# A change to a kernel

A Trainium2 kernel in raw Bass. Each change is traced through the code before it is run; then its result is given, and at the end why.

## The inputs

From the reference program:

~~~python
kernel_name = 'mk_dlrm_tower_d1_rec_r8_6a1820'
~~~

The reference program's inputs, by name, type and shape:

~~~text
dense_ctx: float32 [512, 16]
ids: int32 [512, 32]
tbl_0: float32 [125000, 32]
tbl_1: float32 [12500, 32]
tbl_2: float32 [125000, 32]
tbl_3: float32 [12500, 32]
tbl_4: float32 [125000, 32]
tbl_5: float32 [1000, 32]
tbl_6: float32 [1000, 32]
tbl_7: float32 [12500, 32]
tbl_8: float32 [1250, 32]
tbl_9: float32 [125000, 32]
tbl_10: float32 [1250, 32]
tbl_11: float32 [1250, 32]
tbl_12: float32 [1250, 32]
tbl_13: float32 [1000, 32]
tbl_14: float32 [125000, 32]
tbl_15: float32 [1250, 32]
tbl_16: float32 [125000, 32]
tbl_17: float32 [125000, 32]
tbl_18: float32 [1250, 32]
tbl_19: float32 [12500, 32]
tbl_20: float32 [1000, 32]
tbl_21: float32 [1250, 32]
tbl_22: float32 [1250, 32]
tbl_23: float32 [12500, 32]
tbl_24: float32 [12500, 32]
tbl_25: float32 [1250, 32]
tbl_26: float32 [1000, 32]
tbl_27: float32 [1000, 32]
tbl_28: float32 [12500, 32]
tbl_29: float32 [1000, 32]
tbl_30: float32 [1250, 32]
tbl_31: float32 [1000, 32]
W_top1: float32 [272, 512]
b_top1: float32 [512]
W_top2: float32 [512, 256]
b_top2: float32 [256]
W_top3: float32 [256, 1]
L0_rec_filter_0: float32 [1, 1024, 128]
L0_rec_filter_1: float32 [1, 4096, 128]
~~~

## The kernel

This version passes the check below.

~~~python
from contextlib import ExitStack
import concourse.bass as bass
from concourse import mybir
FIELDS, DIM, BATCH = 32, 32, 512
MAPS = 128
QUARTERS = 128 // FIELDS
ROWS = BATCH // QUARTERS
TILES = 4
CHUNKS = ROWS // TILES
COLS = TILES * 128
RUN = TILES * DIM
SHIFTS = 4
GROUPS = 4
SPLIT = 2
WHOLE = GROUPS - SPLIT
BANK = 512
X_REST = 3 + 1
HEADS = BANK // MAPS
BANKS = FIELDS // HEADS
ORDER = ["ADAADADA", "ADADADAD"] * (TILES // 2)
A_BANKS, D_BANKS = ([order.count(who) for order in ORDER] for who in "AD")
A_BEFORE, D_BEFORE = ([sum(banks[:i]) for i in range(TILES + 1)] for banks in (A_BANKS, D_BANKS))
A_CHUNK, D_CHUNK = A_BEFORE[TILES], D_BEFORE[TILES]
DRING, ARING = 4, 2
SEL_WIDE = 2 * 128 - QUARTERS
CTX, TOP1, TOP2 = 16, 512, 256
T1, T2 = TOP1 // 128, TOP2 // 128
W_PIECES = BANKS
W_EARLY = 6
W_PIECE = FIELDS * MAPS // W_PIECES
HALVES = [banks * HEADS // 2 for banks in A_BANKS]
FOLDS = {8: [(slice(0, 4), slice(4, 8)), (slice(0, 2), slice(2, 4))],
         10: [(slice(0, 5), slice(5, 10)), (slice(0, 2), slice(2, 4)), (slice(0, 1), slice(4, 5))]}
WARM_UPS = 14
HOLD_UPS = 8
TOP_PEEL = 4
LEAD = 3
def dlrm_tower(nc, table, ids, dense, w0a, w0b, w0c, w1, wt1, bt1, wt2, bt2, wt3, select, identity, out):
    fp32, f32r, i32 = mybir.dt.float32, mybir.dt.float32r, mybir.dt.int32
    ALU = mybir.AluOpType
    ACT = mybir.ActivationFunctionType
    AX = mybir.AxisListType
    with ExitStack() as ctx:
        def sb(name, shape, dt=fp32):
            return ctx.enter_context(nc.sbuf_tensor(name, shape, dt))
        def sem(name):
            return ctx.enter_context(nc.semaphore(name))
        x_rows = nc.dram_tensor("x_rows", (2, 2 * FIELDS, COLS), fp32, kind="Internal").ap()
        raw_ids = sb("raw_ids", [128, ROWS + 1], i32)
        all_ids = sb("all_ids", [128, ROWS], i32)
        emb = [sb(f"emb{p}", [128, RUN]) for p in range(2)]
        weigh = [sb(f"weigh{p}", [128, TILES, FIELDS]) for p in range(2)]
        x_same = [sb(f"x_same{p}", [128, COLS]) for p in range(2)]
        x_shift = [sb(f"x_shift{p}", [128, GROUPS, COLS]) for p in range(2)]
        x_pair = [sb(f"x_pair{p}", [3 * FIELDS, 2, COLS]) for p in range(2)]
        z = [sb(f"z{p}", [128, GROUPS, COLS]) for p in range(2)]
        z_hi = sb("z_hi", [128, SPLIT, COLS], f32r)
        z_lo = sb("z_lo", [128, SPLIT, COLS], f32r)
        z_last = [sb(f"z_last{p}", [3 * FIELDS, COLS]) for p in range(2)]
        z_parts = [sb(f"z_parts{p}", [3 * FIELDS, COLS], f32r) for p in range(2)]
        v = sb("v", [128, GROUPS, MAPS])
        v_hi = sb("v_hi", [128, SPLIT, MAPS], f32r)
        v_lo = sb("v_lo", [128, SPLIT, MAPS], f32r)
        v_last = sb("v_last", [3 * FIELDS, MAPS])
        v_parts = sb("v_parts", [3 * FIELDS, MAPS], f32r)
        cur1 = [sb(f"cur1_{p}", [128, COLS]) for p in range(2)]
        cur_hi = [sb(f"cur_hi{p}", [128, COLS], f32r) for p in range(2)]
        cur_lo = [sb(f"cur_lo{p}", [128, COLS], f32r) for p in range(2)]
        w_raw = sb("w_raw", [128, FIELDS * MAPS])
        w_hi = sb("w_hi", [128, FIELDS * MAPS], f32r)
        w_lo = sb("w_lo", [128, FIELDS * MAPS], f32r)
        prod = [sb(f"prod{i}", [128, A_BANKS[i] * HEADS, MAPS]) for i in range(TILES)]
        side = [sb(f"side{p}", [128, TILES, MAPS]) for p in range(2)]
        v_b = side[0]
        cur2_hi = [sb(f"cur2_hi{p}", [128, TILES, MAPS], f32r) for p in range(2)]
        cur2_lo = [sb(f"cur2_lo{p}", [128, TILES, MAPS], f32r) for p in range(2)]
        sel_wide = sb("sel_wide", [128, SEL_WIDE])
        sel = [sb(f"sel{p}", [128, 128], f32r) for p in range(2)]
        ident = sb("ident", [128, 128])
        pool1 = sb("pool1", [128, TILES, CHUNKS * QUARTERS])
        ctx_sb = sb("ctx_sb", [CTX, BATCH])
        wt1_ctx = sb("wt1_ctx", [CTX, TOP1])
        bt1_sb = sb("bt1_sb", [128, T1])
        bt2_sb = sb("bt2_sb", [128, T2])
        wt3_sb = sb("wt3_sb", [128, T2])
        wt1_hi, wt1_lo = sb("wt1_hi", [128, 2, TOP1], f32r), sb("wt1_lo", [128, 2, TOP1], f32r)
        wt2_hi, wt2_lo = sb("wt2_hi", [128, T1, TOP2], f32r), sb("wt2_lo", [128, T1, TOP2], f32r)
        wt1_raw = w_raw[:, 0:2 * TOP1].rearrange("p (k n) -> p k n", k=2)
        wt2_raw = w_raw[:, 2 * TOP1:2 * TOP1 + T1 * TOP2].rearrange("p (k n) -> p k n", k=T1)
        h2 = w_raw[:, 2 * TOP1 + T1 * TOP2:2 * TOP1 + T1 * TOP2 + T2 * BATCH].rearrange("n (f b) -> n f b", f=T2)
        pool1_hi, pool1_lo = (sb(f"pool1_{half}", [128, BATCH], f32r)[:, :] for half in ("hi", "lo"))
        pool2_rows = x_same[0].rearrange("x (i n) -> x i n", i=TILES)
        h1 = z[0]
        h1_hi, h1_lo = (w[:, 0:T1 * BATCH].rearrange("n (f b) -> n f b", f=T1) for w in (w_hi, w_lo))
        pool2_hi, pool2_lo = (w[:, T1 * BATCH:(T1 + 1) * BATCH] for w in (w_hi, w_lo))
        top_pieces = [(raw[:, k:k + BANK // n, :], hi[:, k:k + BANK // n, :], lo[:, k:k + BANK // n, :])
                      for raw, hi, lo, blocks, n in ((wt1_raw, wt1_hi, wt1_lo, 2, TOP1), (wt2_raw, wt2_hi, wt2_lo, T1, TOP2))
                      for k in range(0, blocks, BANK // n)]
        top_pieces.append((pool1[:, :, :].rearrange("n i x -> n (i x)"), pool1_hi, pool1_lo))
        y_sb = z[1][0:1, 0, :]
        def ps(name):
            return ctx.enter_context(nc.psum_tensor(name, [128, BANK], fp32))
        t_dve = [ps(f"t_dve{r}") for r in range(DRING)]
        t_act = [ps(f"t_act{r}") for r in range(ARING)]
        acc1 = ps("acc1")
        acc_pool2 = ps("acc_pool2")
        ids_loaded, v_loaded, sel_loaded, top_loaded = (
            sem("ids_loaded"), sem("v_loaded"), sem("sel_loaded"), sem("top_loaded"))
        w_loaded = [sem(f"w_loaded{k}") for k in range(W_PIECES)]
        gathered = [sem(f"gathered{p}") for p in range(2)]
        rows_written = [sem(f"rows_written{p}") for p in range(2)]
        x_first = [sem(f"x_first{p}") for p in range(2)]
        x_rest = [sem(f"x_rest{p}") for p in range(2)]
        out_written = sem("out_written")
        ids_ready = sem("ids_ready")
        v_ready, wh_ready, wl_ready = sem("v_ready"), sem("wh_ready"), sem("wl_ready")
        weigh_ready = sem("weigh_ready")
        z_ready = sem("z_ready")
        z_rounded = sem("z_rounded")
        pair_rounded, z_lo_ready = sem("pair_rounded"), sem("z_lo_ready")
        z_parts_ready = sem("z_parts_ready")
        layer1_done = sem("layer1_done")
        hi_ready, cur1_ready = sem("hi_ready"), sem("cur1_ready")
        lo_ready = sem("lo_ready")
        pool1_ready = sem("pool1_ready")
        dve_bank, act_bank = sem("dve_bank"), sem("act_bank")
        added = sem("added")
        weighed = sem("weighed")
        halved = [sem(f"halved{p}") for p in range(2)]
        folded = sem("folded")
        side_ready = sem("side_ready")
        sel_ready = sem("sel_ready")
        cur2_hi_ready = sem("cur2_hi_ready")
        cur2_ready = sem("cur2_ready")
        pool2_done = sem("pool2_done")
        pool2_rows_ready = sem("pool2_rows_ready")
        pool2_turned = sem("pool2_turned")
        pool2_hi_ready, pool2_lo_ready = sem("pool2_hi_ready"), sem("pool2_lo_ready")
        top_hi_ready, top_lo_ready = sem("top_hi_ready"), sem("top_lo_ready")
        last_folded = sem("last_folded")
        h1_hi_ready = sem("h1_hi_ready")
        h1_own = sem("h1_own")
        h1_given = sem("h1_given")
        h1_lo_ready = sem("h1_lo_ready")
        top1_done, top2_done, top3_done = sem("top1_done"), sem("top2_done"), sem("top3_done")
        h2_ready, y_ready = sem("h2_ready"), sem("y_ready")
        block = ctx.enter_context(nc.Block())
        def wait(eng, s, value):
            if not (isinstance(value, int) and value <= 0):
                eng.wait_ge(s, value)
        def over_chunks(eng, chunk, head=2, tail=2, after_head=None):
            for c in range(head):
                chunk(c, c % 2)
            if after_head is not None:
                after_head()
            with eng.Fori(head // 2, (CHUNKS - tail) // 2) as pair:
                for parity in range(2):
                    chunk(pair * 2 + parity, parity)
            for c in range(CHUNKS - tail, CHUNKS):
                chunk(c, c % 2)
        def before(c, parity):
            return (c - parity) // 2
        @block.sync
        def _(sp):
            sp.dma_start(raw_ids[:, :], ids).then_inc(ids_loaded, 16)
            def chunk(c, p):
                turn = before(c, p) + 1
                wait(sp, layer1_done, c - 1)
                sp.wait_ge(gathered[p], turn * (16 * TILES))
                rows = x_rows[p].rearrange("h (q c) -> q h c", q=QUARTERS)
                sp.dma_start(rows[:, 0:FIELDS], emb[p][:, :]).then_inc(rows_written[p], 16)
                sp.dma_start(rows[:, FIELDS:2 * FIELDS], emb[p][:, :]).then_inc(rows_written[p], 16)
                sp.wait_ge(rows_written[p], turn * (16 * 2))
                src = x_rows[p]
                first, stride = src.offset, COLS
                def shifted(first_group, groups):
                    return bass.AP(src.tensor, first + first_group * stride,
                                   [[stride, FIELDS], [GROUPS * stride, SHIFTS], [1, groups * COLS]])
                sp.dma_start(x_same[p][:, :],
                             bass.AP(src.tensor, first, [[stride, FIELDS], [0, SHIFTS], [1, COLS]])).then_inc(x_first[p], 16)
                sp.dma_start(x_shift[p][:, 0:WHOLE, :].rearrange("p g c -> p (g c)"),
                             shifted(0, WHOLE)).then_inc(x_first[p], 16)
                for copy in range(3):
                    sp.dma_start(x_pair[p][copy * FIELDS:(copy + 1) * FIELDS, :, :],
                                 bass.AP(src.tensor, first, [[stride, FIELDS], [FIELDS // 2 * stride, 2], [1, COLS]])
                                 ).then_inc(x_rest[p], 16)
                sp.dma_start(x_shift[p][:, WHOLE:GROUPS, :].rearrange("p g c -> p (g c)"),
                             shifted(WHOLE, SPLIT)).then_inc(x_rest[p], 16)
            def top_loads():
                sp.wait_ge(wl_ready, W_PIECES)
                sp.dma_start(ctx_sb[:, :], dense).then_inc(top_loaded, 16)
                sp.dma_start(ident[:, :], identity).then_inc(top_loaded, 16)
                sp.dma_start(wt1_raw, wt1[0:256, :].rearrange("(k p) n -> p k n", p=128)).then_inc(top_loaded, 16)
                sp.dma_start(wt1_ctx[:, :], wt1[256:256 + CTX, :]).then_inc(top_loaded, 16)
                sp.dma_start(bt1_sb[:, :], bt1).then_inc(top_loaded, 16)
                sp.dma_start(wt2_raw, wt2.rearrange("(k p) n -> p k n", p=128)).then_inc(top_loaded, 16)
                sp.dma_start(bt2_sb[:, :], bt2).then_inc(top_loaded, 16)
                sp.dma_start(wt3_sb[:, :], wt3).then_inc(top_loaded, 16)
            over_chunks(sp, chunk, after_head=top_loads)
            sp.wait_ge(y_ready, 1)
            sp.dma_start(out, y_sb[:, :]).then_inc(out_written, 16)
            sp.wait_ge(out_written, 16)
        @block.gpsimd
        def _(pool):
            def gather(c, which):
                p = c % 2
                if which[0] == 0:
                    wait(pool, rows_written[p], before(c, p) * (16 * 2))
                    wait(pool, weigh_ready, c - 1)
                for i in which:
                    nc.gpsimd.indirect_dma_start(
                        emb[p][:, i * DIM:(i + 1) * DIM], None, table,
                        bass.IndirectOffsetOnAxis(ap=all_ids[:, c * TILES + i:c * TILES + i + 1], axis=0)
                        ).then_inc(gathered[p], 16)
            def lower_last(c, p):
                low = slice(0, FIELDS)
                pool.wait_ge(z_rounded, c)
                nc.gpsimd.tensor_tensor(z_parts[p][low, :], z_last[p][low, :], z_parts[p][low, :].bitcast(fp32),
                                        ALU.subtract).then_inc(z_parts_ready, 1)
            def halve(c, i):
                dst, other = slice(0, HALVES[i]), slice(HALVES[i], 2 * HALVES[i])
                pool.wait_ge(weighed, c * A_CHUNK + A_BEFORE[i + 1])
                pool.wait_ge(added, (c * D_CHUNK + D_BEFORE[i + 1]) * HEADS)
                nc.gpsimd.dma_start(prod[i][:, dst, :].rearrange("x h n -> x (h n)"),
                                    prod[i][:, other, :].rearrange("x h n -> x (h n)"),
                                    accum_op=ALU.add).then_inc(halved[i % 2], 16)
            def fold(c, i, p, halve_here=False):
                src, half = prod[i], HALVES[i]
                if halve_here:
                    pool.wait_ge(weighed, c * A_CHUNK + A_BEFORE[i + 1])
                    pool.wait_ge(added, (c * D_CHUNK + D_BEFORE[i + 1]) * HEADS)
                else:
                    pool.wait_ge(halved[i % 2], (c * (TILES // 2) + i // 2 + 1) * 16)
                done = c * sum(len(FOLDS[h]) for h in HALVES) + sum(len(FOLDS[h]) for h in HALVES[:i])
                steps = [(slice(0, half), slice(half, 2 * half))] * halve_here + FOLDS[half]
                for step, (dst, other) in enumerate(steps):
                    if step > 0:
                        pool.wait_ge(folded, done + step)
                    nc.gpsimd.tensor_tensor(src[:, dst, :], src[:, dst, :], src[:, other, :], ALU.add).then_inc(folded, 1)
                pool.wait_ge(folded, done + len(steps))
                if i == 0:
                    wait(pool, cur2_ready, c - 1)
                nc.gpsimd.tensor_tensor(side[p][:, i, :], src[:, 0, :], src[:, 1, :], ALU.add).then_inc(side_ready, 1)
            def lower_top(n):
                raw, hi, lo = top_pieces[n]
                pool.wait_ge(top_hi_ready, n + 1)
                nc.gpsimd.tensor_tensor(lo, raw, hi.bitcast(fp32), ALU.subtract).then_inc(top_lo_ready, 1)
            pool.wait_ge(ids_ready, 1)
            for c in range(LEAD):
                gather(c, range(TILES))
            lower_last(1, 1)
            def chunk(c, p):
                ahead = c + LEAD < CHUNKS
                for i in range(TILES - (c == CHUNKS - 1)):
                    if ahead and i < 2:
                        gather(c + LEAD, (2 * i, 2 * i + 1))
                    here = c == CHUNKS - 1 and i == TILES - 2
                    if not here:
                        halve(c, i)
                    if i > 0:
                        fold(c, i - 1, p)
                    elif c > 0:
                        fold(c - 1, TILES - 1, 1 - p)
                    if here:
                        fold(c, i, p, halve_here=True)
                    if not ahead and i % 2 == 1:
                        n = (c - (CHUNKS - LEAD)) * 2 + i // 2
                        if n < len(top_pieces):
                            lower_top(n)
                if c + 2 < CHUNKS:
                    lower_last(c + 2, p)
            for c in range(CHUNKS):
                chunk(c, c % 2)
        @block.scalar
        def _(act):
            act.dma_start(v[:, :, :], w0a).then_inc(v_loaded, 16)
            act.dma_start(v_b[:, :, :], w0b).then_inc(v_loaded, 16)
            act.dma_start(v_last[:, :], bass.AP(w0c.tensor, w0c.offset, [[0, 3], [MAPS, FIELDS], [1, MAPS]])
                          ).then_inc(v_loaded, 16)
            def load_w(k):
                w = slice(k * W_PIECE, (k + 1) * W_PIECE)
                act.dma_start(w_raw[:, w], w1[:, w]).then_inc(w_loaded[k], 16)
            def upper_w(k):
                w = slice(k * W_PIECE, (k + 1) * W_PIECE)
                act.wait_ge(w_loaded[k], 16)
                nc.scalar.activation(w_hi[:, w], w_raw[:, w], ACT.Copy).then_inc(wh_ready, 1)
            def relu1(c, p):
                act.wait_ge(layer1_done, c + 1)
                wait(act, act_bank, (c - 1) * A_CHUNK)
                nc.scalar.activation(cur_hi[p][:, :].rearrange("m (i q d) -> m i q d", i=TILES, q=QUARTERS),
                                     acc1[:, :].rearrange("m (q i d) -> m i q d", i=TILES, q=QUARTERS),
                                     ACT.Relu).then_inc(hi_ready, 1)
                wait(act, pool1_ready, c - 1)
                nc.scalar.activation(cur1[p][:, :], acc1[:, :], ACT.Relu).then_inc(cur1_ready, 1)
            def round_last(c, p):
                act.wait_ge(z_ready, c * 3 + 2)
                wait(act, layer1_done, c - 1)
                nc.scalar.activation(z_parts[p][:, :], z_last[p][:, :], ACT.Copy).then_inc(z_rounded, 1)
            def round_pair(c, p):
                act.wait_ge(z_ready, c * 3 + 3)
                act.wait_ge(layer1_done, c)
                nc.scalar.activation(z_hi[:, :, :], z[p][:, WHOLE:GROUPS, :], ACT.Copy).then_inc(pair_rounded, 1)
            def relu2(c, p):
                act.wait_ge(side_ready, (c + 1) * TILES)
                wait(act, pool2_done, c - 1)
                nc.scalar.activation(cur2_hi[p][:, :, :], side[p][:, :, :], ACT.Relu).then_inc(cur2_hi_ready, 1)
            def weigh_tile(c, i, p):
                tile = c * TILES + i
                wait(act, side_ready, tile - TILES + 1)
                if i == 0:
                    act.wait_ge(weigh_ready, c + 1)
                banks = [k for k, who in enumerate(ORDER[i]) if who == "A"]
                for a, k in enumerate(banks):
                    n = A_BEFORE[i] + a
                    act.wait_ge(act_bank, c * A_CHUNK + n + 1)
                    for j in range(HEADS):
                        h = HEADS * k + j
                        last = nc.scalar.activation(prod[i][:, HEADS * a + j, :],
                                                    t_act[n % ARING][:, j * MAPS:(j + 1) * MAPS], ACT.Copy,
                                                    scale=weigh[p][:, i, h:h + 1])
                    last.then_inc(weighed, 1)
            def upper_top(n):
                raw, hi, lo = top_pieces[n]
                if n == 0:
                    act.wait_ge(top_loaded, 16 * 8)
                if n == len(top_pieces) - 1:
                    act.wait_ge(pool1_ready, CHUNKS)
                    act.wait_ge(layer1_done, CHUNKS)
                nc.scalar.activation(hi, raw, ACT.Copy).then_inc(top_hi_ready, 1)
            def chunk(c, p):
                for i in range(TILES):
                    weigh_tile(c, i, p)
                    if i == 0 and not (isinstance(c, int) and c + 1 >= CHUNKS):
                        round_pair(c + 1, 1 - p)
                    if i == 2 and isinstance(c, int) and c == CHUNKS - 1:
                        upper_top(len(top_pieces) - 1)
                    if i == 0 and isinstance(c, int) and c == 0:
                        round_last(1, 1)
                    if i == 0 and isinstance(c, int) and 0 <= c - (CHUNKS - TOP_PEEL) < len(top_pieces) - 1:
                        upper_top(c - (CHUNKS - TOP_PEEL))
                    if i == 2 and not (isinstance(c, int) and c == 0):
                        relu2(c - 1, 1 - p)
                    if i == 1 and not (isinstance(c, int) and c + 1 >= CHUNKS):
                        relu1(c + 1, 1 - p)
                    if i == 2 and not (isinstance(c, int) and c + 2 >= CHUNKS):
                        round_last(c + 2, p)
            for k in range(W_EARLY):
                load_w(k)
            for k in range(W_EARLY):
                upper_w(k)
            act.wait_ge(x_rest[0], 16 * X_REST)
            for k in range(W_EARLY, W_PIECES):
                load_w(k)
            act.dma_start(sel_wide[:, :], select).then_inc(sel_loaded, 16)
            upper_w(W_EARLY)
            relu1(0, 0)
            for k in range(W_EARLY + 1, W_PIECES):
                upper_w(k)
            over_chunks(act, chunk, tail=TOP_PEEL)
            relu2(CHUNKS - 1, (CHUNKS - 1) % 2)
            act.wait_ge(pool2_turned, 1)
            nc.scalar.activation(pool2_hi, t_act[0][:, :], ACT.Copy).then_inc(pool2_hi_ready, 1)
            act.wait_ge(top_loaded, 16 * 8)
            for f in range(T1):
                act.wait_ge(top1_done, f + 1)
                nc.scalar.activation(h1_hi[:, f, :], t_dve[f][:, :], ACT.Relu, bias=bt1_sb[:, f:f + 1]).then_inc(h1_hi_ready, 1)
            for f in range(T1 // 2, T1):
                nc.scalar.activation(h1[:, f, :], t_dve[f][:, :], ACT.Relu, bias=bt1_sb[:, f:f + 1]).then_inc(h1_given, 1)
            for f in range(T2):
                act.wait_ge(top2_done, f + 1)
                nc.scalar.activation(h2[:, f, :], t_act[f][:, :], ACT.Relu, bias=bt2_sb[:, f:f + 1]).then_inc(h2_ready, 1)
            act.wait_ge(top3_done, 1)
            nc.scalar.activation(y_sb[:, :], acc1[0:1, :], ACT.Copy).then_inc(y_ready, 1)
        @block.vector
        def _(dve):
            dve.wait_ge(ids_loaded, 16)
            nc.vector.tensor_tensor(all_ids[:, :], raw_ids[:, 0:ROWS], raw_ids[:, ROWS:ROWS + 1].to_broadcast([128, ROWS]),
                                    ALU.add).then_inc(ids_ready, 1)
            def transpose(c, p):
                dve.wait_ge(gathered[p], (before(c, p) + 1) * (16 * TILES))
                wait(dve, weighed, (c - 1) * A_CHUNK)
                wait(dve, added, (c - 1) * (D_CHUNK * HEADS))
                nc.vector.transpose(weigh[p][:, :, :].rearrange("p i h -> p (i h)"), emb[p][:, :]).then_inc(weigh_ready, 1)
            def products(c, p, which):
                turn = before(c, p) + 1
                if which == 0:
                    dve.wait_ge(x_first[p], turn * (16 * 2))
                    wait(dve, layer1_done, c - 1)
                elif which == 2:
                    dve.wait_ge(x_rest[p], turn * (16 * X_REST))
                if which < 2:
                    g = slice(which * 2, which * 2 + 2)
                    nc.vector.tensor_tensor(z[p][:, g, :], x_shift[p][:, g, :],
                                            x_same[p][:, None, :].to_broadcast([128, 2, COLS]),
                                            ALU.mult).then_inc(z_ready, 1)
                else:
                    nc.vector.tensor_tensor(z_last[p][:, :], x_pair[p][:, 0, :], x_pair[p][:, 1, :],
                                            ALU.mult).then_inc(z_ready, 1)
            def lower_pair(c, p):
                dve.wait_ge(pair_rounded, c)
                for k in range(SPLIT):
                    nc.vector.tensor_tensor(z_lo[:, k, :], z[p][:, WHOLE + k, :], z_hi[:, k, :].bitcast(fp32),
                                            ALU.subtract).then_inc(z_lo_ready, 1)
            def lower(c, p):
                dve.wait_ge(cur1_ready, c + 1)
                wait(dve, act_bank, (c - 1) * A_CHUNK)
                nc.vector.tensor_tensor(
                    cur_lo[p][:, :].rearrange("m (i q d) -> m i q d", i=TILES, q=QUARTERS),
                    cur1[p][:, :].rearrange("m (q i d) -> m i q d", i=TILES, q=QUARTERS),
                    cur_hi[p][:, :].bitcast(fp32).rearrange("m (i q d) -> m i q d", i=TILES, q=QUARTERS),
                    ALU.subtract).then_inc(lo_ready, 1)
            def pooling1(c, p):
                dst = pool1[:, :, bass.ds(c * QUARTERS, QUARTERS)]
                nc.vector.tensor_reduce(dst.rearrange("m i q -> m q i"),
                                        cur1[p][:, :].rearrange("m (q i d) -> m q i d", i=TILES, q=QUARTERS),
                                        AX.X, ALU.add).then_inc(pool1_ready, 1)
            def add_tile(c, i, p):
                if i == 0:
                    dve.wait_ge(weigh_ready, c + 1)
                banks = [k for k, who in enumerate(ORDER[i]) if who == "D"]
                heads = (c * D_CHUNK + D_BEFORE[i]) * HEADS
                for d, k in enumerate(banks):
                    dve.wait_ge(dve_bank, c * D_CHUNK + D_BEFORE[i] + d + 1)
                    for j in range(HEADS):
                        h, step = HEADS * k + j, HEADS * d + j
                        src = t_dve[(p * D_CHUNK + D_BEFORE[i] + d) % DRING][:, j * MAPS:(j + 1) * MAPS]
                        dst = prod[i][:, step % 2, :]
                        w = weigh[p][:, i, h:h + 1]
                        if step < 2:
                            if step == 0:
                                dve.wait_ge(weighed, c * A_CHUNK + A_BEFORE[i] + 1)
                        else:
                            dve.wait_ge(added, heads + step - 1)
                        nc.vector.scalar_tensor_tensor(dst, src, w, dst, ALU.mult, ALU.add).then_inc(added, 1)
            def last_fold(p):
                src = prod[TILES - 1]
                dve.wait_ge(weighed, CHUNKS * A_CHUNK)
                dve.wait_ge(added, CHUNKS * D_CHUNK * HEADS)
                for step, wide in enumerate((8, 4, 2)):
                    if step > 0:
                        dve.wait_ge(last_folded, step)
                    nc.vector.tensor_tensor(src[:, 0:wide, :], src[:, 0:wide, :], src[:, wide:2 * wide, :],
                                            ALU.add).then_inc(last_folded, 1)
                dve.wait_ge(last_folded, 3)
                nc.vector.tensor_tensor(side[p][:, TILES - 1, :], src[:, 0, :], src[:, 1, :], ALU.add).then_inc(side_ready, 1)
            def lower2(c, p):
                dve.wait_ge(cur2_hi_ready, c + 1)
                wait(dve, pool2_done, c - 1)
                nc.vector.scalar_tensor_tensor(cur2_lo[p][:, :, :], side[p][:, :, :], 0.0,
                                               cur2_hi[p][:, :, :].bitcast(fp32), ALU.max,
                                               ALU.subtract).then_inc(cur2_ready, 1)
            def place(c, p):
                wait(dve, pool2_done, c - 1)
                nc.vector.tensor_copy(sel[p][:, :], sel_wide[:, bass.ds(c * -QUARTERS + (CHUNKS - 1) * QUARTERS, 128)]
                                      ).then_inc(sel_ready, 1)
            dve.wait_ge(v_loaded, 48)
            nc.vector.tensor_tensor(v[:, :, :], v[:, :, :], v_b[:, :, :], ALU.add).then_inc(v_ready, 1)
            dve.wait_ge(v_ready, 1)
            nc.vector.tensor_copy(v_hi[:, :, :], v[:, WHOLE:GROUPS, :]).then_inc(v_ready, 1)
            dve.wait_ge(v_ready, 2)
            nc.vector.tensor_tensor(v_lo[:, :, :], v[:, WHOLE:GROUPS, :], v_hi[:, :, :].bitcast(fp32),
                                    ALU.subtract).then_inc(v_ready, 1)
            nc.vector.tensor_copy(v_parts[:, :], v_last[:, :]).then_inc(v_ready, 1)
            low = slice(2 * FIELDS, 3 * FIELDS)
            dve.wait_ge(v_ready, 1 + 3)
            nc.vector.tensor_tensor(v_parts[low, :], v_last[low, :], v_parts[low, :].bitcast(fp32),
                                    ALU.subtract).then_inc(v_ready, 1)
            transpose(0, 0)
            def lower_w(k):
                w = slice(k * W_PIECE, (k + 1) * W_PIECE)
                dve.wait_ge(wh_ready, k + 1)
                nc.vector.tensor_tensor(w_lo[:, w], w_raw[:, w], w_hi[:, w].bitcast(fp32), ALU.subtract).then_inc(wl_ready, 1)
            for k in range(W_EARLY):
                lower_w(k)
            for which in (0, 2, 1):
                products(0, 0, which)
            lower_w(W_EARLY)
            lower(0, 0)
            for k in range(W_EARLY + 1, W_PIECES):
                lower_w(k)
            pooling1(0, 0)
            for which in (0, 2, 1):
                products(1, 1, which)
            def chunk(c, p):
                fixed = isinstance(c, int)
                more1, more2 = not (fixed and c + 1 >= CHUNKS), not (fixed and c + 2 >= CHUNKS)
                if more1:
                    transpose(c + 1, 1 - p)
                add_tile(c, 0, p)
                if more1:
                    lower_pair(c + 1, 1 - p)
                place(c, p)
                add_tile(c, 1, p)
                if more2:
                    products(c + 2, p, 0)
                    products(c + 2, p, 2)
                add_tile(c, 2, p)
                if more1:
                    lower(c + 1, 1 - p)
                    pooling1(c + 1, 1 - p)
                if not (fixed and c == 0):
                    lower2(c - 1, 1 - p)
                add_tile(c, 3, p)
                if more2:
                    products(c + 2, p, 1)
            dve.wait_ge(sel_loaded, 16)
            over_chunks(dve, chunk)
            last_fold((CHUNKS - 1) % 2)
            lower2(CHUNKS - 1, (CHUNKS - 1) % 2)
            dve.wait_ge(pool2_done, CHUNKS)
            nc.vector.tensor_copy(pool2_rows.rearrange("x i n -> x (i n)"), acc_pool2[:, :]).then_inc(pool2_rows_ready, 1)
            dve.wait_ge(pool2_turned, 1)
            dve.wait_ge(pool2_hi_ready, 1)
            nc.vector.tensor_tensor(pool2_lo, t_act[0][:, :], pool2_hi.bitcast(fp32), ALU.subtract).then_inc(pool2_lo_ready, 1)
            dve.wait_ge(top_loaded, 16 * 8)
            for f in range(T1):
                dve.wait_ge(h1_hi_ready, f + 1)
                if f < T1 // 2:
                    nc.vector.tensor_scalar(h1[:, f, :], t_dve[f][:, :], bt1_sb[:, f:f + 1], 0.0, ALU.add, ALU.max
                                            ).then_inc(h1_own, 1)
                    dve.wait_ge(h1_own, f + 1)
                else:
                    dve.wait_ge(h1_given, f - T1 // 2 + 1)
                nc.vector.tensor_tensor(h1_lo[:, f, :], h1[:, f, :], h1_hi[:, f, :].bitcast(fp32), ALU.subtract
                                        ).then_inc(h1_lo_ready, 1)
        @block.tensor
        def _(pe):
            def first_layer1():
                low = slice(0, FIELDS)
                for which, operands in enumerate(([(v[:, g, :], z[0][:, g, :]) for g in range(WHOLE)],
                                                  [(v_last[low, :], z_last[0][low, :])],
                                                  [(v[:, g, :], z[0][:, g, :]) for g in range(WHOLE, GROUPS)])):
                    pe.wait_ge(z_ready, which + 1)
                    for k, (weights, rows) in enumerate(operands):
                        last = nc.tensor.matmul(acc1[:, :], weights, rows, start=which == 0 and k == 0,
                                                stop=which == 2 and k == SPLIT - 1)
                last.then_inc(layer1_done, 1)
            def layer1(c, p, groups):
                if groups[0] == 0:
                    pe.wait_ge(lo_ready, c)
                    pe.wait_ge(cur1_ready, c)
                for g in groups:
                    if g < WHOLE:
                        if g == 0:
                            pe.wait_ge(z_ready, c * 3 + 1)
                        nc.tensor.matmul(acc1[:, :], v[:, g, :], z[p][:, g, :], start=g == 0, stop=False)
                    elif g < GROUPS:
                        k = g - WHOLE
                        pe.wait_ge(z_lo_ready, (c - 1) * SPLIT + k + 1)
                        for weights, rows in ((v_hi, z_hi), (v_lo, z_hi), (v_hi, z_lo)):
                            nc.tensor.matmul(acc1[:, :], weights[:, k, :], rows[:, k, :], start=False, stop=False)
                    else:
                        pe.wait_ge(z_parts_ready, c)
                        nc.tensor.matmul(acc1[:, :], v_parts[:, :], z_parts[p][:, :], start=False,
                                         stop=True).then_inc(layer1_done, 1)
            def layer2(c, i, p):
                cols = slice(i * 128, (i + 1) * 128)
                if i == 0:
                    pe.wait_ge(hi_ready, c + 1)
                    pe.wait_ge(lo_ready, c + 1)
                for k in range(BANKS):
                    if isinstance(c, int) and c == 0 and i == 0:
                        pe.wait_ge(wl_ready, k + 1)
                    before_k = ORDER[i][:k].count(ORDER[i][k])
                    if ORDER[i][k] == "D":
                        n = c * D_CHUNK + D_BEFORE[i] + before_k
                        bank, done = t_dve[(p * D_CHUNK + D_BEFORE[i] + before_k) % DRING], dve_bank
                        wait(pe, added, (n - DRING + 1) * HEADS)
                    else:
                        n = c * A_CHUNK + A_BEFORE[i] + before_k
                        bank, done = t_act[(A_BEFORE[i] + before_k) % ARING], act_bank
                        wait(pe, weighed, n - ARING + 1)
                    w = slice(k * BANK, (k + 1) * BANK)
                    nc.tensor.matmul(bank[:, :], cur_hi[p][:, cols], w_hi[:, w], start=True, stop=False)
                    nc.tensor.matmul(bank[:, :], cur_hi[p][:, cols], w_lo[:, w], start=False, stop=False)
                    nc.tensor.matmul(bank[:, :], cur_lo[p][:, cols], w_hi[:, w], start=False, stop=True).then_inc(done, 1)
            def pooling(c, p):
                pe.wait_ge(cur2_ready, c + 1)
                pe.wait_ge(sel_ready, c + 1)
                first, last = isinstance(c, int) and c == 0, isinstance(c, int) and c == CHUNKS - 1
                nc.tensor.matmul(acc_pool2[:, :], sel[p][:, :], cur2_hi[p][:, :, :].rearrange("p i n -> p (i n)"),
                                 start=first, stop=False)
                nc.tensor.matmul(acc_pool2[:, :], sel[p][:, :], cur2_lo[p][:, :, :].rearrange("p i n -> p (i n)"),
                                 start=False, stop=last).then_inc(pool2_done, 1)
            def warm_up(times, bank):
                for _ in range(times):
                    nc.tensor.matmul(bank[:, :], w_hi[:, 0:128], w_hi[:, 0:BANK], start=True, stop=True)
            def top_ctx(f):
                nc.tensor.matmul(t_dve[f][:, :], wt1_ctx[:, f * 128:(f + 1) * 128], ctx_sb[:, :], start=False, stop=False)
            pe.wait_ge(wh_ready, HEADS)
            pe.wait_ge(rows_written[0], 16 * 2)
            warm_up(WARM_UPS, t_dve[DRING - 1])
            pe.wait_ge(v_ready, 1 + 4)
            first_layer1()
            warm_up(HOLD_UPS, t_dve[DRING - 1])
            def chunk(c, p):
                fixed = isinstance(c, int)
                more = not (fixed and c + 1 >= CHUNKS)
                layer2(c, 0, p)
                if more:
                    layer1(c + 1, 1 - p, range(0, 2))
                layer2(c, 1, p)
                if more:
                    layer1(c + 1, 1 - p, range(2, GROUPS + 1))
                layer2(c, 2, p)
                layer2(c, 3, p)
                if not (fixed and c == 0):
                    pooling(c - 1, 1 - p)
            over_chunks(pe, chunk)
            pe.wait_ge(top_loaded, 16 * 8)
            pe.wait_ge(top_lo_ready, len(top_pieces))
            for f in range(T1):
                pe.wait_ge(added, CHUNKS * D_CHUNK * HEADS)
                rows = slice(f * 128, (f + 1) * 128)
                for w, x in ((wt1_hi, pool1_hi), (wt1_lo, pool1_hi), (wt1_hi, pool1_lo)):
                    nc.tensor.matmul(t_dve[f][:, :], w[:, 0, rows], x, start=w is wt1_hi and x is pool1_hi, stop=False)
            top_ctx(0)
            top_ctx(1)
            warm_up(HOLD_UPS, acc1)
            pooling(CHUNKS - 1, (CHUNKS - 1) % 2)
            top_ctx(2)
            pe.wait_ge(weighed, CHUNKS * A_CHUNK)
            pe.wait_ge(pool2_rows_ready, 1)
            for i in range(TILES):
                last = nc.tensor.transpose(t_act[0][:, i * 128:(i + 1) * 128], pool2_rows[:, i, :], ident[:, :])
            last.then_inc(pool2_turned, 1)
            top_ctx(3)
            def pool2_upper(f):
                for w in (wt1_hi, wt1_lo):
                    nc.tensor.matmul(t_dve[f][:, :], w[:, 1, f * 128:(f + 1) * 128], pool2_hi, start=False, stop=False)
            def h1_upper(k):
                pe.wait_ge(h1_hi_ready, k + 1)
                for f in range(T2):
                    for w in (wt2_hi, wt2_lo):
                        nc.tensor.matmul(t_act[f][:, :], w[:, k, f * 128:(f + 1) * 128], h1_hi[:, k, :],
                                         start=k == 0 and w is wt2_hi, stop=False)
            pe.wait_ge(pool2_hi_ready, 1)
            for f in range(T1 - 1):
                pool2_upper(f)
            pe.wait_ge(pool2_lo_ready, 1)
            for f in range(T1):
                nc.tensor.matmul(t_dve[f][:, :], wt1_hi[:, 1, f * 128:(f + 1) * 128], pool2_lo, start=False,
                                 stop=True).then_inc(top1_done, 1)
                if f == 0:
                    pool2_upper(T1 - 1)
            h1_upper(0)
            for k in range(T1):
                if k + 1 < T1:
                    h1_upper(k + 1)
                pe.wait_ge(h1_lo_ready, k + 1)
                for f in range(T2):
                    last = nc.tensor.matmul(t_act[f][:, :], wt2_hi[:, k, f * 128:(f + 1) * 128], h1_lo[:, k, :],
                                            start=False, stop=k == T1 - 1)
                    if k == T1 - 1:
                        last.then_inc(top2_done, 1)
            for k in range(T2):
                pe.wait_ge(h2_ready, k + 1)
                last = nc.tensor.matmul(acc1[0:1, :], wt3_sb[:, k:k + 1], h2[:, k, :], start=k == 0, stop=k == T2 - 1)
            last.then_inc(top3_done, 1)
def kernel(**inputs):
    import numpy as np
    import concourse.bacc as bacc
    from concourse import mybir
    from concourse.bass_utils import run_bass_kernel_spmd
    def host(name):
        return np.asarray(inputs[name])
    tables = [host(f"tbl_{f}") for f in range(FIELDS)]
    starts = np.concatenate([[0], np.cumsum([t.shape[0] for t in tables])[:-1]]).astype(np.int32)
    shift, field = np.arange(SHIFTS * GROUPS)[:, None], np.arange(FIELDS)[None, :]
    w0 = host("L0_rec_filter_0").reshape(FIELDS, FIELDS, MAPS)
    def by_group(a):
        return a.reshape(SHIFTS, GROUPS, FIELDS, MAPS).transpose(2, 0, 1, 3).reshape(128, GROUPS, MAPS)
    turned = w0[(field + shift) % FIELDS, field]
    turned[0] = 0.0
    arrays = {
        "table": np.concatenate(tables),
        "ids": np.concatenate([host("ids").reshape(QUARTERS, ROWS, FIELDS).transpose(0, 2, 1).reshape(128, ROWS),
                               np.tile(starts, QUARTERS)[:, None]], axis=1),
        "dense": host("dense_ctx").reshape(QUARTERS, CHUNKS, TILES, CTX).transpose(3, 2, 1, 0).reshape(CTX, BATCH),
        "w0a": by_group(w0[field, (field + shift) % FIELDS]),
        "w0b": by_group(turned),
        "w0c": w0[np.arange(FIELDS), (np.arange(FIELDS) + FIELDS // 2) % FIELDS],
        "w1": host("L0_rec_filter_1").reshape(FIELDS, MAPS, MAPS).transpose(1, 0, 2).reshape(MAPS, FIELDS * MAPS),
        "wt1": host("W_top1"),
        "bt1": host("b_top1").reshape(T1, 128).T,
        "wt2": host("W_top2"),
        "bt2": host("b_top2").reshape(T2, 128).T,
        "wt3": host("W_top3").reshape(T2, 128).T,
        "select": np.pad(np.repeat(np.eye(QUARTERS, dtype=np.float32), DIM, axis=0),
                         ((0, 0), (128 - QUARTERS, 128 - QUARTERS))),
        "identity": np.eye(128, dtype=np.float32),
    }
    nc = bacc.Bacc("TRN2", target_bir_lowering=False, num_devices=1)
    given, args = {}, []
    for name, a in arrays.items():
        a = np.ascontiguousarray(a)
        given[f"{name}_dram"] = a
        args.append(nc.dram_tensor(f"{name}_dram", a.shape, mybir.dt.from_np(a.dtype), kind="ExternalInput").ap())
    args.append(nc.dram_tensor("y_dram", (1, BATCH), mybir.dt.float32, kind="ExternalOutput").ap())
    dlrm_tower(nc, *args)
    result = run_bass_kernel_spmd(nc, [given], core_ids=[0])
    y = result.results[0]["y_dram"]
    return y.reshape(TILES, CHUNKS, QUARTERS).transpose(2, 1, 0).reshape(BATCH, 1)
~~~

## The check

Each version is built for the chip and then run in the instruction-level simulator with its race detector on. The run must end, and the outputs must be finite and agree with the reference within bounds. A version can fail by a data race, a semaphore race, a deadlock, NaN or inf, wrong values, a read of memory that it has not written, or a refusal by the build. The simulator fills memory that was never written with NaN and refuses most reads of bytes that still belong to an earlier tile. The race detector takes semaphore waits and drains, with what follows from them, as order. Queue order serves between TensorE's matmuls and transposes, except in the row-tile case below; on another engine it does not order a compute instruction's write after an earlier compute instruction's read, whatever the distance. It also counts as data races, when nothing orders them, two engines on one PSUM bank and 32-partition quadrant, reads included; two matmuls from different row tiles of one tiling mode into one bank and quadrant; and two Pool instructions in which different Q7 cores both read or both write the same 16 partitions, the cores being counted from each operand's start partition. A wait on an engine's compute instruction covers its earlier compute instructions. Most reads of SBUF or PSUM bytes last written under another tensor's name are refused, padding included.

## Change 1, to the kernel above

~~~diff
--- before.py
+++ after.py
@@ -11,8 +11,7 @@
 RUN = TILES * DIM
 SHIFTS = 4
 GROUPS = 4
-SPLIT = 2
-WHOLE = GROUPS - SPLIT
+WHOLE = GROUPS // 2
 BANK = 512
 X_REST = 3 + 1
 HEADS = BANK // MAPS
@@ -54,13 +53,13 @@
         x_shift = [sb(f"x_shift{p}", [128, GROUPS, COLS]) for p in range(2)]
         x_pair = [sb(f"x_pair{p}", [3 * FIELDS, 2, COLS]) for p in range(2)]
         z = [sb(f"z{p}", [128, GROUPS, COLS]) for p in range(2)]
-        z_hi = sb("z_hi", [128, SPLIT, COLS], f32r)
-        z_lo = sb("z_lo", [128, SPLIT, COLS], f32r)
+        z_hi = sb("z_hi", [128, GROUPS, COLS], f32r)
+        z_lo = sb("z_lo", [128, GROUPS, COLS], f32r)
         z_last = [sb(f"z_last{p}", [3 * FIELDS, COLS]) for p in range(2)]
         z_parts = [sb(f"z_parts{p}", [3 * FIELDS, COLS], f32r) for p in range(2)]
         v = sb("v", [128, GROUPS, MAPS])
-        v_hi = sb("v_hi", [128, SPLIT, MAPS], f32r)
-        v_lo = sb("v_lo", [128, SPLIT, MAPS], f32r)
+        v_hi = sb("v_hi", [128, GROUPS, MAPS], f32r)
+        v_lo = sb("v_lo", [128, GROUPS, MAPS], f32r)
         v_last = sb("v_last", [3 * FIELDS, MAPS])
         v_parts = sb("v_parts", [3 * FIELDS, MAPS], f32r)
         cur1 = [sb(f"cur1_{p}", [128, COLS]) for p in range(2)]
@@ -78,8 +77,6 @@
         sel = [sb(f"sel{p}", [128, 128], f32r) for p in range(2)]
         ident = sb("ident", [128, 128])
         pool1 = sb("pool1", [128, TILES, CHUNKS * QUARTERS])
-        ctx_sb = sb("ctx_sb", [CTX, BATCH])
-        wt1_ctx = sb("wt1_ctx", [CTX, TOP1])
         bt1_sb = sb("bt1_sb", [128, T1])
         bt2_sb = sb("bt2_sb", [128, T2])
         wt3_sb = sb("wt3_sb", [128, T2])
@@ -87,8 +84,11 @@
         wt2_hi, wt2_lo = sb("wt2_hi", [128, T1, TOP2], f32r), sb("wt2_lo", [128, T1, TOP2], f32r)
         wt1_raw = w_raw[:, 0:2 * TOP1].rearrange("p (k n) -> p k n", k=2)
         wt2_raw = w_raw[:, 2 * TOP1:2 * TOP1 + T1 * TOP2].rearrange("p (k n) -> p k n", k=T1)
+        spare = 2 * TOP1 + T1 * TOP2 + T2 * BATCH
+        ctx_sb = w_raw[0:CTX, spare:spare + BATCH]
+        wt1_ctx = w_raw[0:CTX, spare + BATCH:spare + BATCH + TOP1]
         h2 = w_raw[:, 2 * TOP1 + T1 * TOP2:2 * TOP1 + T1 * TOP2 + T2 * BATCH].rearrange("n (f b) -> n f b", f=T2)
-        pool1_hi, pool1_lo = (sb(f"pool1_{half}", [128, BATCH], f32r)[:, :] for half in ("hi", "lo"))
+        pool1_hi, pool1_lo = z_hi[:, 0, :], z_lo[:, 0, :]
         pool2_rows = x_same[0].rearrange("x (i n) -> x i n", i=TILES)
         h1 = z[0]
         h1_hi, h1_lo = (w[:, 0:T1 * BATCH].rearrange("n (f b) -> n f b", f=T1) for w in (w_hi, w_lo))
@@ -117,6 +117,7 @@
         weigh_ready = sem("weigh_ready")
         z_ready = sem("z_ready")
         z_rounded = sem("z_rounded")
+        layer1_half = sem("layer1_half")
         pair_rounded, z_lo_ready = sem("pair_rounded"), sem("z_lo_ready")
         z_parts_ready = sem("z_parts_ready")
         layer1_done = sem("layer1_done")
@@ -185,7 +186,7 @@
                                  bass.AP(src.tensor, first, [[stride, FIELDS], [FIELDS // 2 * stride, 2], [1, COLS]])
                                  ).then_inc(x_rest[p], 16)
                 sp.dma_start(x_shift[p][:, WHOLE:GROUPS, :].rearrange("p g c -> p (g c)"),
-                             shifted(WHOLE, SPLIT)).then_inc(x_rest[p], 16)
+                             shifted(WHOLE, GROUPS - WHOLE)).then_inc(x_rest[p], 16)
             def top_loads():
                 sp.wait_ge(wl_ready, W_PIECES)
                 sp.dma_start(ctx_sb[:, :], dense).then_inc(top_loaded, 16)
@@ -296,10 +297,15 @@
                 act.wait_ge(z_ready, c * 3 + 2)
                 wait(act, layer1_done, c - 1)
                 nc.scalar.activation(z_parts[p][:, :], z_last[p][:, :], ACT.Copy).then_inc(z_rounded, 1)
-            def round_pair(c, p):
-                act.wait_ge(z_ready, c * 3 + 3)
-                act.wait_ge(layer1_done, c)
-                nc.scalar.activation(z_hi[:, :, :], z[p][:, WHOLE:GROUPS, :], ACT.Copy).then_inc(pair_rounded, 1)
+            def round_pair(c, p, which):
+                g = slice(which * 2, which * 2 + 2)
+                act.wait_ge(z_ready, c * 3 + 1 + 2 * which)
+                act.wait_ge((layer1_half, layer1_done)[which], c - which)
+                nc.scalar.activation(z_hi[:, g, :], z[p][:, g, :], ACT.Copy).then_inc(pair_rounded, 1)
+            def place(c, p):
+                wait(act, pool2_done, c - 1)
+                nc.scalar.copy(sel[p][:, :], sel_wide[:, bass.ds(c * -QUARTERS + (CHUNKS - 1) * QUARTERS, 128)]
+                               ).then_inc(sel_ready, 1)
             def relu2(c, p):
                 act.wait_ge(side_ready, (c + 1) * TILES)
                 wait(act, pool2_done, c - 1)
@@ -330,8 +336,12 @@
             def chunk(c, p):
                 for i in range(TILES):
                     weigh_tile(c, i, p)
-                    if i == 0 and not (isinstance(c, int) and c + 1 >= CHUNKS):
-                        round_pair(c + 1, 1 - p)
+                    if i == 0 and not (isinstance(c, int) and (c == 0 or c + 1 >= CHUNKS)):
+                        round_pair(c + 1, 1 - p, 1)
+                    if i == 2:
+                        place(c, p)
+                    if i == 3 and not (isinstance(c, int) and c + 2 >= CHUNKS):
+                        round_pair(c + 2, p, 0)
                     if i == 2 and isinstance(c, int) and c == CHUNKS - 1:
                         upper_top(len(top_pieces) - 1)
                     if i == 0 and isinstance(c, int) and c == 0:
@@ -356,6 +366,7 @@
             relu1(0, 0)
             for k in range(W_EARLY + 1, W_PIECES):
                 upper_w(k)
+            act.wait_ge(sel_loaded, 16)
             over_chunks(act, chunk, tail=TOP_PEEL)
             relu2(CHUNKS - 1, (CHUNKS - 1) % 2)
             act.wait_ge(pool2_turned, 1)
@@ -396,10 +407,10 @@
                 else:
                     nc.vector.tensor_tensor(z_last[p][:, :], x_pair[p][:, 0, :], x_pair[p][:, 1, :],
                                             ALU.mult).then_inc(z_ready, 1)
-            def lower_pair(c, p):
-                dve.wait_ge(pair_rounded, c)
-                for k in range(SPLIT):
-                    nc.vector.tensor_tensor(z_lo[:, k, :], z[p][:, WHOLE + k, :], z_hi[:, k, :].bitcast(fp32),
+            def lower_pair(c, p, which):
+                dve.wait_ge(pair_rounded, (c - 2) * 2 + which + 1)
+                for g in (which * 2, which * 2 + 1):
+                    nc.vector.tensor_tensor(z_lo[:, g, :], z[p][:, g, :], z_hi[:, g, :].bitcast(fp32),
                                             ALU.subtract).then_inc(z_lo_ready, 1)
             def lower(c, p):
                 dve.wait_ge(cur1_ready, c + 1)
@@ -449,16 +460,12 @@
                 nc.vector.scalar_tensor_tensor(cur2_lo[p][:, :, :], side[p][:, :, :], 0.0,
                                                cur2_hi[p][:, :, :].bitcast(fp32), ALU.max,
                                                ALU.subtract).then_inc(cur2_ready, 1)
-            def place(c, p):
-                wait(dve, pool2_done, c - 1)
-                nc.vector.tensor_copy(sel[p][:, :], sel_wide[:, bass.ds(c * -QUARTERS + (CHUNKS - 1) * QUARTERS, 128)]
-                                      ).then_inc(sel_ready, 1)
             dve.wait_ge(v_loaded, 48)
             nc.vector.tensor_tensor(v[:, :, :], v[:, :, :], v_b[:, :, :], ALU.add).then_inc(v_ready, 1)
             dve.wait_ge(v_ready, 1)
-            nc.vector.tensor_copy(v_hi[:, :, :], v[:, WHOLE:GROUPS, :]).then_inc(v_ready, 1)
+            nc.vector.tensor_copy(v_hi[:, :, :], v[:, :, :]).then_inc(v_ready, 1)
             dve.wait_ge(v_ready, 2)
-            nc.vector.tensor_tensor(v_lo[:, :, :], v[:, WHOLE:GROUPS, :], v_hi[:, :, :].bitcast(fp32),
+            nc.vector.tensor_tensor(v_lo[:, :, :], v[:, :, :], v_hi[:, :, :].bitcast(fp32),
                                     ALU.subtract).then_inc(v_ready, 1)
             nc.vector.tensor_copy(v_parts[:, :], v_last[:, :]).then_inc(v_ready, 1)
             low = slice(2 * FIELDS, 3 * FIELDS)
@@ -487,9 +494,8 @@
                 if more1:
                     transpose(c + 1, 1 - p)
                 add_tile(c, 0, p)
-                if more1:
-                    lower_pair(c + 1, 1 - p)
-                place(c, p)
+                if more1 and not (fixed and c == 0):
+                    lower_pair(c + 1, 1 - p, 1)
                 add_tile(c, 1, p)
                 if more2:
                     products(c + 2, p, 0)
@@ -503,6 +509,7 @@
                 add_tile(c, 3, p)
                 if more2:
                     products(c + 2, p, 1)
+                    lower_pair(c + 2, p, 0)
             dve.wait_ge(sel_loaded, 16)
             over_chunks(dve, chunk)
             last_fold((CHUNKS - 1) % 2)
@@ -533,22 +540,25 @@
                     pe.wait_ge(z_ready, which + 1)
                     for k, (weights, rows) in enumerate(operands):
                         last = nc.tensor.matmul(acc1[:, :], weights, rows, start=which == 0 and k == 0,
-                                                stop=which == 2 and k == SPLIT - 1)
+                                                stop=which == 2 and k == GROUPS - WHOLE - 1)
                 last.then_inc(layer1_done, 1)
             def layer1(c, p, groups):
                 if groups[0] == 0:
                     pe.wait_ge(lo_ready, c)
                     pe.wait_ge(cur1_ready, c)
                 for g in groups:
-                    if g < WHOLE:
-                        if g == 0:
-                            pe.wait_ge(z_ready, c * 3 + 1)
-                        nc.tensor.matmul(acc1[:, :], v[:, g, :], z[p][:, g, :], start=g == 0, stop=False)
+                    if g < GROUPS and isinstance(c, int) and c == 1:
+                        pe.wait_ge(z_ready, c * 3 + 1 + 2 * (g // 2))
+                        last = nc.tensor.matmul(acc1[:, :], v[:, g, :], z[p][:, g, :], start=g == 0, stop=False)
+                        if g == WHOLE - 1:
+                            last.then_inc(layer1_half, 1)
                     elif g < GROUPS:
-                        k = g - WHOLE
-                        pe.wait_ge(z_lo_ready, (c - 1) * SPLIT + k + 1)
+                        pe.wait_ge(z_lo_ready, (c - 2) * GROUPS + g + 1)
                         for weights, rows in ((v_hi, z_hi), (v_lo, z_hi), (v_hi, z_lo)):
-                            nc.tensor.matmul(acc1[:, :], weights[:, k, :], rows[:, k, :], start=False, stop=False)
+                            last = nc.tensor.matmul(acc1[:, :], weights[:, g, :], rows[:, g, :],
+                                                    start=g == 0 and rows is z_hi and weights is v_hi, stop=False)
+                        if g == WHOLE - 1:
+                            last.then_inc(layer1_half, 1)
                     else:
                         pe.wait_ge(z_parts_ready, c)
                         nc.tensor.matmul(acc1[:, :], v_parts[:, :], z_parts[p][:, :], start=False,
~~~

### Trace

1. The hunks, in diff order.
 - `SPLIT` goes; `WHOLE = GROUPS // 2` = 2.
 - `z_hi`, `z_lo` become `[128, 4, 512]`; `v_hi`, `v_lo` become `[128, 4, 128]`.
 - `ctx_sb`, `wt1_ctx` become views of `w_raw`; `pool1_hi`, `pool1_lo` become `z_hi[:, 0, :]`, `z_lo[:, 0, :]`.
 - New semaphore `layer1_half`.
 - The SP shift load uses `GROUPS - WHOLE`.
 - ACT: `round_pair` gains `which` and waits on `(layer1_half, layer1_done)[which]`; `place` moves here; calls are moved in `chunk`; a wait on `sel_loaded` is added.
 - DVE: `lower_pair` gains `which`; `place` is removed; `v_hi`, `v_lo` cover 4 groups; calls are moved.
 - PE: `layer1` takes plain fp32 for chunk 1 only and rounded parts from chunk 2 on, and increments `layer1_half` after group 1.

2. Space. Growth is 8192 for `z_hi`/`z_lo` and 2048 for `v_hi`/`v_lo`; removed are 4096 for the two context tensors and 4096 for the pool1 halves, so net +2048 bytes per partition. Full sum of the new version:
 - ids 516 + 512, `emb` 1024, `weigh` 1024: 3076.
 - `x_same` 4096, `x_shift` 16384, `x_pair` 8192, `z` 16384, `z_hi`/`z_lo` 16384, `z_last` 4096, `z_parts` 4096: 72708.
 - `v` 2048, `v_hi`/`v_lo` 4096, `v_last`/`v_parts` 1024: 79876.
 - `cur1`, `cur_hi`, `cur_lo` 12288; three `w` tensors 49152: 141316.
 - `prod` with A counts 5, 4, 5, 4 at 2048 each, 36864: 178180.
 - `side`, `cur2_hi`, `cur2_lo` 12288; `sel_wide` 1008; `sel` 1024; `ident` 512; `pool1` 2048: 195060.
 - biases 32, `wt1` parts 8192, `wt2` parts 8192: 211476.
 The Trainium skill's SBUF page gives about 208 KiB usable, 212992 bytes. About 1500 bytes remain, so it fits narrowly.

3. The `w_raw` views. `spare` = 1024 + 1024 + 1024 = 3072; `ctx_sb` takes columns 3072:3584 and `wt1_ctx` 3584:4096, which is exactly `FIELDS * MAPS`. The views are disjoint from `wt1_raw`, `wt2_raw` and `h2`. `top_loads` begins with `sp.wait_ge(wl_ready, W_PIECES)`, 8 increments of `lower_w`, each behind `wh_ready`, so every read of `w_raw` has ended before the DMA. The tensor name stays the same.

4. `pool1_hi` on `z_hi[:, 0, :]`. The last `upper_top` waits for `layer1_done` of 32, so all of PE's reads of `z_hi` and `z_lo` are over, and with them DVE's, because PE waited on `z_lo_ready`. `lower_top` follows `top_hi_ready`. No `round_pair` is issued after chunk 29's call for chunk 31 and chunk 30's second half. This place holds.

5. `place` on ACT. `sel_wide` is loaded by ACT's own DMA, and `act.wait_ge(sel_loaded, 16)` stands before `over_chunks`. For c = 0 the window starts at 124 and ends at 252, the tensor's width; for c = 31 it starts at 0. `wait(act, pool2_done, c - 1)` guards reuse of `sel[p]`. An SBUF copy with f32r output is ordinary for ScalarE.

6. `z` reuse. `products(c, p, 0)` waits `layer1_done` of c - 1, chunk c - 2 finished. From chunk 2 on the readers of `z` are ACT and DVE, but PE's finish implies `z_lo_ready`, which implies `pair_rounded`. The write is therefore ordered after both reads.

7. `lower_pair` counts. Calls of `round_pair` go: chunk 0 at i = 3, (2, which 0); chunk 1 at i = 0, (2, which 1); chunk 1 at i = 3, (3, which 0). The wait `(c - 2) * 2 + which + 1` gives 1, 2, 3 for these. `z_lo_ready` then rises by 2 per call, and PE's `(c - 2) * GROUPS + g + 1` gives 1 to 4 for chunk 2, 5 to 8 for chunk 3. The counts agree.

8. The release wait in `round_pair`: `act.wait_ge((layer1_half, layer1_done)[which], c - which)`. For which = 0 it is `layer1_half >= c`; for which = 1 it is `layer1_done >= c - 1`. Is each value the one that frees `z_hi`? `layer1_half` is incremented at `if g == WHOLE - 1: last.then_inc(layer1_half, 1)`, in both branches of `layer1`. `first_layer1` has only `last.then_inc(layer1_done, 1)`. So layer1(1) brings it to 1, layer1(2) to 2, and layer1(c) to c. The readers of groups 0 and 1 that must end before chunk c's write are those of chunk c - 1, value c - 1. The line asks for c, the half done by chunk c itself.

9. By hand for the first such call. ACT, chunk 0, i = 3: `round_pair(2, 0, 0)` waits `z_ready` of 7, which DVE gives in chunk 0, then `layer1_half >= 2`. PE, chunk 0, runs `layer1(1, 1, range(0, 2))`, the plain branch, and `layer1_half` becomes 1. PE's second increment lies in chunk 1, in `layer1(2, 0, range(0, 2))`, which first does `pe.wait_ge(z_lo_ready, 1)` for g = 0. `z_lo_ready` is incremented only by `lower_pair`. Its first call is `lower_pair(2, 0, 0)` at the end of DVE's chunk 0, since `lower_pair(c + 1, 1 - p, 1)` is skipped by `not (fixed and c == 0)`. That call waits `pair_rounded >= 1`. `pair_rounded` is incremented only by `round_pair`, whose which = 1 call is skipped on ACT for `c == 0`, so its first increment is the blocked instruction itself.

10. The circle: ACT waits for PE's `layer1_half` 2; PE waits for DVE's `z_lo_ready` 1; DVE waits for ACT's `pair_rounded` 1. Does any other increment break it? `layer1_half` has no other writer and is not preset. No schedule avoids it.

11. For which = 1, `layer1_done >= c - 1` means only chunk c - 2 has finished, so `z_hi` groups 2 and 3 could be overwritten while chunk c - 1 is read. That first call is in ACT's chunk 1, chunk 2's half, and chunk 1 read no `z_hi`; a real overlap would need chunk 3, beyond the stop.

12. Forecast: the stop in chunk 0 is certain on every schedule and comes before the weak `layer1_done` release can matter. The space sum is close but fits, and no race appears among the accesses before the stop. The expected failure is a deadlock among ACT, PE and DVE.

Verdict before the run: it deadlocks (chance of passing: 3 in 100).

### Result

The version deadlocked.

~~~text
DeadlockException: Deadlock detected!
simulate(): machine quiescent with 38 timeline(s) still parked — deadlock:
  core 0 I-2105: parked on SemWait { wait: SyncWait { sync_type: semaphore, id: 128, ant_name: Some("layer1_half"), wait_mode: sem_ge_imm, wait_value: Some(2), wait_reg: None }, receive_overhead_ns: 8 }
  core 0 I-244: parked on SemWait { wait: SyncWait { sync_type: semaphore, id: 125, ant_name: Some("weigh_ready"), wait_mode: sem_ge_imm, wait_value: Some(3), wait_reg: None }, receive_overhead_ns: 8 }
  core 0 I-3237: parked on SemWait { wait: SyncWait { sync_type: semaphore, id: 129, ant_name: Some("pair_rounded"), wait_mode: sem_ge_imm, wait_value: Some(1), wait_reg: None }, receive_overhead_ns: 7 }
  core 0 I-4516: parked on SemWait { wait: SyncWait { sync_type: semaphore, id: 140, ant_name: Some("weighed"), wait_mode: sem_ge_imm, wait_value: Some(19), wait_reg: None }, receive_overhead_ns: 29 }
[cut]
~~~

## Trying a fix

Steps 8 to 10 found this: I-2105 is parked on `layer1_half` 2 and I-3237 on `pair_rounded` 1, the two waits named there. Step 11 names the opposite slip in the same line, one too low for `layer1_done`. A repair needs c - 1 and c respectively.

~~~diff
--- before.py
+++ after.py
@@ -301,5 +301,5 @@
                 g = slice(which * 2, which * 2 + 2)
                 act.wait_ge(z_ready, c * 3 + 1 + 2 * which)
-                act.wait_ge((layer1_half, layer1_done)[which], c - which)
+                act.wait_ge((layer1_half, layer1_done)[which], c - 1 + which)
                 nc.scalar.activation(z_hi[:, g, :], z[p][:, g, :], ACT.Copy).then_inc(pair_rounded, 1)
             def place(c, p):
~~~

The first call now needs `layer1_half` 1, which the plain `layer1(1, 1, range(0, 2))` supplies without any rounded part. The second half waits for `layer1_done` c, given in PE's chunk c - 2, before ACT's call in chunk c - 1. Both free the `z_hi` and `z_lo` groups exactly. Remaining risk lies in parts the stop hid: `place` on ACT, the `w_raw` views and rounding error; their counts agree when traced. Chance of passing: 88 in 100.

The patched version passed the check.

The run confirms that the deadlock is gone and that no second fault was behind it; the patched version was not run on a chip. For `which` 0 the patch cures the fault and gives up no part of the change. "A repair needs c - 1 and c respectively" and "one too low for `layer1_done`" are false. For `which` 1, c only states order that `weigh_tile(c - 1, 0)` already gives, and no run tested that half alone. For `which` 0, c - 1 is the highest value that can be met, and a lower one would also do: `weigh_tile(c - 2, 3)`, just before the call, already waits for matmuls that PE issues after groups 0 and 1 of `layer1(c - 1)`.

## Why change 1 failed

The rule comes from the code: a wait may not require an increment that only follows the waiting instruction. Before the change the `z_hi` release asked `layer1_done` for c, which `layer1(c - 1, ...)` gives; the new `layer1_half` has no increment in `first_layer1`, so its count for the same reader is one lower. A chip would hang too: the Trainium skill's page on hangs names an unsatisfiable set of semaphore waits as a cause; not run.

The trace in hindsight. The forecast was right; steps 8 and 9 decided it with the count of `layer1_half`.

Step 10, "PE waits for DVE's `z_lo_ready` 1", is false: PE parks earlier, in `layer2(1, 0, 1)`. Its third A bank is n = 20 and waits for `weighed` >= 19, while ACT has given 18 and stands behind its own wait. ACT and PE alone therefore close the circle. Step 9, "which first does `pe.wait_ge(z_lo_ready, 1)`", is false: `lo_ready` and `cur1_ready` are waited on before it.

Step 11, "could be overwritten while chunk c - 1 is read", and step 12's "weak `layer1_done` release can matter", are false. Before that call, `weigh_tile(c - 1, 0)` waits for `act_bank` increments of PE's `layer2(c - 1, 0)`, issued after `layer1(c - 1)`, and the Trainium skill's TensorE page has matmuls complete in program order. The patched version writes that order out as a wait for c.

Space fits, as step 2's sum said: the build passed.

To carry over. When one wait line serves two semaphores through an index expression, evaluate its value for each choice at the first call, and check that no increment it needs can come only from behind the wait itself, and that the buffer's previous readers are ordered before the write, by this wait or by another.
